# A change to a kernel

A Trainium2 kernel in raw Bass. Each change is traced through the code before it is run; then its result is given, and at the end why.

## The inputs

From the reference program:

~~~python
kernel_name = 'mk_sandwich_d2_jaxref_r8_d471f6'
~~~

The reference program's inputs, by name, type and shape:

~~~text
L0_attn_x: float32 [2, 1024, 128]
L0_attn_Wq: float32 [128, 128]
L0_attn_Wk: float32 [128, 128]
L0_attn_Wv: float32 [128, 128]
L0_attn_Wproj: float32 [128, 128]
L0_attn_bproj: float32 [128]
L0_attn_Wpre: float32 [128, 128]
L0_attn_bpre: float32 [128]
L0_attn_pi: float32 [1]
L0_ffn_router_weight: float32 [8, 128]
L0_ffn_ff_pre_act_weight: float32 [8, 512, 128]
L0_ffn_gate_weight: float32 [8, 512, 128]
L0_ffn_ff_post_act_weight: float32 [8, 128, 512]
L1_attn_Wq: float32 [128, 128]
L1_attn_Wk: float32 [32, 128]
L1_attn_Wv: float32 [32, 128]
L1_attn_Wo: float32 [128, 128]
L1_attn_E: float32 [255, 8]
L1_ffn_fc1_A: float32 [32, 128, 64]
L1_ffn_fc1_B: float32 [32, 64, 512]
L1_ffn_fc2_A: float32 [32, 512, 64]
L1_ffn_fc2_B: float32 [32, 64, 128]
L1_ffn_fc1_logits: float32 [32]
L1_ffn_fc2_logits: float32 [32]
~~~

## The kernel

This version passes the check below. Parts that the changes do not touch are left out, as marked.

~~~python
from contextlib import ExitStack, contextmanager
import concourse.bass as bass
from concourse import mybir
from concourse.alu_op_type import AluOpType as ALU
P = 128
B, N, C = 2, 1024, 128
TOK = B * N
NT = TOK // P
QT_N = N // P
H, DH = 16, 8
SPLIT = 3
KR = SPLIT * SPLIT * DH
E, DFF, TOPK = 8, 512, 2
CAP = -(-5 * TOK * TOPK // (4 * E))
FT = DFF // P
# ... lines 16 to 23 left out
BAND = 512
REL = 3 * P
GKV = 4
# ... lines 27 to 35 left out
SCORE_SCALE = DH ** -0.5
class Chain:
    def __init__(self, eng, sem):
        self.eng, self.sem, self.n = eng, sem, 0
    def __call__(self, ins):
        self.n += 1
        ins.then_inc(self.sem, 1)
        self.eng.wait_ge(self.sem, self.n)
class Phase:
    def __init__(self, nc, tag):
        self.nc, self.tag, self.ctx, self.sems = nc, tag, ExitStack(), []
    def sb(self, name, shape, dt=F32):
        return self.ctx.enter_context(self.nc.sbuf_tensor(f"{self.tag}_{name}", shape, dt))
    def pb(self, name, shape, dt=F32):
        return self.ctx.enter_context(self.nc.psum_tensor(f"{self.tag}_{name}", shape, dt))
    def sem(self, name):
        s = self.nc.alloc_semaphore(f"{self.tag}_{name}")
        self.sems.append(s)
        return s
@contextmanager
def phase(nc, tag):
    ph = Phase(nc, tag)
    yield ph
    nc.clear_and_free_semaphores(ph.sems)
    nc.all_engine_barrier()
    ph.ctx.close()
def spread(ap, shape):
    return ap.to_broadcast(shape)
def layer_norm(nc, tag, src, dst=None, add_to=None):
    with phase(nc, tag) as ph:
        normed = ph.sb("normed", [P, NT, C]) if dst is None else dst
        stats, agg = ph.sb("stats", [P, NT, 6]), ph.sb("agg", [P, NT, 2])
        var, rstd = ph.sb("var", [P, NT]), ph.sb("rstd", [P, NT])
        s_var, s_std, s_own = ph.sem("var"), ph.sem("std"), ph.sem("own")
        with nc.Block() as block:
            @block.vector
            def _(dve):
                own = Chain(dve, s_own)
                for t in range(NT):
                    last = nc.vector.bn_stats(stats[:, t, :], src[:, t, :])
# ... lines 76 to 79 left out
                nc.vector.tensor_scalar(var[:], agg[:, :, 1], EPS_LN, None, ALU.add).then_inc(s_var, 1)
                dve.wait_ge(s_std, 1)
                own(nc.vector.reciprocal(rstd[:], var[:]))
                for t in range(NT):
                    last = nc.vector.tensor_scalar(normed[:, t, :], src[:, t, :], agg[:, t, 0:1], rstd[:, t:t + 1],
                                                   ALU.subtract, ALU.mult)
                own(last)
                if add_to is not None:
                    own(nc.vector.tensor_tensor(add_to[:], add_to[:], normed[:], ALU.add))
            @block.scalar
# ... lines 90 to 103 stand in the diff
    kr, vw = nv * DH, wv.shape[1]
# ... lines 105 to 110 stand in the diff
        psK = ph.pb("psK", [P, 2, HN])
        psV = ph.pb("psV", [P, 2, QT_N // 2, P])
# ... lines 113 to 119 stand in the diff
            def _(pe):
                for n in range(QT_N):
                    last = nc.tensor.transpose(psT[:, n // 4, (n % 4) * P:(n % 4 + 1) * P], xn[:, b * QT_N + n, :], idf[:])
                    if n % 4 == 3:
                        last.then_inc(s_t, 1)
                for c in range(2):
                    pe.wait_ge(s_xT, c + 1)
                    nc.tensor.matmul(psQ[:, c, :], wq, xT[:, half(c)], start=True, stop=True).then_inc(s_q, 1)
                    nc.tensor.matmul(psK[0:kr, c, :], wk, xT[:, half(c)], start=True, stop=True).then_inc(s_k, 1)
                if pre:
                    for c in range(2):
                        nc.tensor.matmul(psT[:, c, :], pre[0][:], xT[:, half(c)], start=True, stop=True).then_inc(s_pm, 1)
                for n in range(QT_N):
                    last = nc.tensor.matmul(psV[:, n // 4, n % 4, 0:vw], xT[:, n * P:(n + 1) * P], wv, start=True, stop=True)
                    if n % 4 == 3:
                        last.then_inc(s_v, 1)
                if pre:
                    negpi, L = logits
                    pe.wait_ge(s_pre, 2)
                    for t in range(QT_N):
                        for c in range(2):
                            if t:
                                pe.wait_ge(s_odd if c else s_even, t)
                            nc.tensor.matmul(psT[:, c, :], pre[2][:, t * P:(t + 1) * P], pre[2][:, half(c)], start=True, stop=True).then_inc(s_l, 1)
            @block.scalar
            def _(act):
# ... lines 146 to 149 left out
                for c in range(2):
                    act.wait_ge(s_q, c + 1)
                    a(qparts[0][:, half(c)], psQ[:, c, :], ACT.Copy, scale=scale).then_inc(s_qhi, 1)
                    act.wait_ge(s_k, c + 1)
                    if far is None:
                        a(kparts[0][0:kr, half(c)], psK[0:kr, c, :], ACT.Copy).then_inc(s_khi, 1)
                    else:
                        a(kparts[0][0:kr, half(c)], psK[0:kr, c, :], ACT.Identity, bias=far[0:kr, 0:1]).then_inc(s_khi, 1)
                    act.wait_ge(s_qr, c + 1)
                    a(qparts[1][:, half(c)], rq[:, c, :], ACT.Copy).then_inc(s_qmid, 1)
                    act.wait_ge(s_kr, c + 1)
                    a(kparts[1][0:kr, half(c)], rk[0:kr, c, :], ACT.Copy).then_inc(s_kmid, 1)
                if pre:
                    for c in range(2):
                        act.wait_ge(s_pm, c + 1)
                        a(pre[2][:, half(c)], psT[:, c, :], ACT.Silu, bias=pre[1][:, 0:1]).then_inc(s_pre, 1)
                    negpi, L = logits
                    for t in range(QT_N):
                        act.wait_ge(s_l, 2 * t + 1)
                        a(L[:, t, 0:HN], psT[:, 0, :], ACT.Copy, scale=negpi[:, 0:1]).then_inc(s_even, 1)
            @block.vector
            def _(dve):
                v = nc.vector
                for c in range(2):
# ... lines 174 to 177 left out
                    if far is None:
                        v.tensor_tensor(rk[0:kr, c, :], psK[0:kr, c, :], kparts[0][0:kr, half(c)], ALU.subtract).then_inc(s_kr, 1)
                    else:
                        v.scalar_tensor_tensor(out=rk[0:kr, c, :], in0=psK[0:kr, c, :], scalar=far[0:kr, 0:1], in1=kparts[0][0:kr, half(c)],
                                               op0=ALU.add, op1=ALU.subtract).then_inc(s_kr, 1)
                    dve.wait_ge(s_qmid, c + 1)
                    v.tensor_tensor(qparts[2][:, half(c)], rq[:, c, :], qparts[1][:, half(c)], ALU.subtract).then_inc(s_qlo, 1)
                    dve.wait_ge(s_kmid, c + 1)
                    v.tensor_tensor(kparts[2][0:kr, half(c)], rk[0:kr, c, :], kparts[1][0:kr, half(c)], ALU.subtract).then_inc(s_klo, 1)
                for c in range(2):
                    dve.wait_ge(s_v, c + 1)
                    v.tensor_copy(V[:, 4 * c:4 * c + 4, :, 0:DH], psV[:, c, :, 0:vw].rearrange("p t (g d) -> p t g d", d=DH))
                if pre:
                    negpi, L = logits
                    for t in range(QT_N):
                        dve.wait_ge(s_l, 2 * t + 2)
                        v.tensor_scalar(L[:, t, HN:N], psT[:, 1, :], negpi[:, 0:1], None, ALU.mult).then_inc(s_odd, 1)
            @block.gpsimd
            def _(pool):
                nc.gpsimd.memset(V[:, :, :, DH:DH + 1], 1.0).then_inc(s_one, 1)
                pool.wait_ge(s_one, 1)
            @block.sync
# ... lines 200 to 218 stand in the diff
                        k_rows(i, knear[1], s_rest)
def attend_quads(nc, tag, b, QT, KT, V, L, attn, con, s_near, s_rest):
    QUADS, J, GRP = H // 4, 4, 4
    NTILE = QT_N * J
    W = DH + 1
    idf, fold = con["idf"], con["fold4"]
    with phase(nc, tag) as ph:
        Z = ph.sb("Z", [P, J, N])
        Pt = ph.sb("Pt", [P, 2, J, N])
        m = ph.sb("m", [P, J])
        touch = ph.sb("touch", [P, 3, J])
        Vh = ph.sb("Vh", [P, QT_N, J, 32])
        Os = ph.sb("Os", [P, GRP * P])
        rz = ph.sb("rz", [P, GRP, J])
        psS = ph.pb("psS", [P, 2, N])
        psT = ph.pb("psT", [P, 2, N // 2])
        psO = ph.pb("psO", [P, GRP * P])
        psF = ph.pb("psF", [P, GRP, P])
        (s_s, s_z, s_sub, s_t, s_exp, s_pv, s_vh, s_os, s_f, s_rz, s_div, s_clear) = (
            ph.sem(n) for n in "s z sub t exp pv vh os f rz div clear".split())
        with nc.Block() as block:
            @block.tensor
            def _(pe):
# ... lines 242 to 249 left out
                def values(hq, qt, first):
                    g = hq * QT_N + qt
                    pe.wait_ge(s_exp, (g + 1) * J * 2)
                    if qt == 0:
                        pe.wait_ge(s_vh, hq + 1)
                    if qt == GRP or (qt == 0 and not first):
                        pe.wait_ge(s_os, hq * 2 + qt // GRP)
# ... lines 257 to 261 left out
                def to_rows(hq, o, first=False):
# ... lines 263 to 265 left out
                    for t in range(GRP):
                        last = nc.tensor.matmul(psF[:, t, 0:J * W], Os[:, t * P:(t + 1) * P], fold[:], start=True, stop=True)
                    last.then_inc(s_f, 1)
                def quad(hq, first=False, final=False):
                    for i in range(NTILE):
# ... lines 271 to 273 left out
                        for half in range(2):
                            if not (first and i == 0):
                                pe.wait_ge(s_exp, u * 2 + (half - 1))
                            for k in range(4):
                                kt = half * 4 + k
                                last = nc.tensor.transpose(psT[:, half, k * P:(k + 1) * P], Z[:, j, kt * P:(kt + 1) * P], idf[:])
                            last.then_inc(s_t, 1)
                        if i + 3 < NTILE:
# ... lines 282 to 288 stand in the diff
                        elif j == 1 and not first:
                            values(hq - 1, QT_N - 1, False)
                        if qt == 5 and j == 1:
# ... lines 292 to 298 stand in the diff
                with pe.Fori(1, QUADS - 1) as hq:
                    quad(hq)
                quad(QUADS - 1, final=True)
                values(QUADS - 1, QT_N - 1, False)
                to_rows(QUADS - 1, 1)
            @block.vector
            def _(dve):
                def divide(hq, o):
                    dve.wait_ge(s_f, hq * 2 + (o + 1))
                    rows = psF[:, :, 0:J * W].rearrange("p t (j d) -> p t j d", d=W)
                    nc.vector.reciprocal(rz[:], rows[:, :, :, DH]).then_inc(s_rz, 1)
                    dve.wait_ge(s_rz, hq * 2 + (o + 1))
                    out = attn[:, b * QT_N + o * GRP:b * QT_N + (o + 1) * GRP, bass.ts(hq, J * DH)]
                    nc.vector.tensor_tensor(out.rearrange("p t (j d) -> p t j d", d=DH), rows[:, :, :, 0:DH],
                                            spread(rz[:].unsqueeze(3), [P, GRP, J, DH]), ALU.mult).then_inc(s_div, 1)
# ... lines 314 to 330 left out
            def _(pool):
                nc.gpsimd.memset(Vh[:], 0.0).then_inc(s_clear, 1)
                pool.wait_ge(s_clear, 1)
                def quad(hq, first=False):
                    for i in range(NTILE):
# ... lines 336 to 339 left out
                        if i == 4:
# ... lines 341 to 343 left out
                            nc.gpsimd.tensor_copy(Vh[:, :, :, 0:W], V[:, :, bass.ds(hq * J, J), :]).then_inc(s_vh, 1)
# ... lines 345 to 348 left out
            def _(act):
                def copy_out(hq, o, first=False):
                    act.wait_ge(s_pv, hq * QT_N + (o + 1) * GRP)
                    if not first:
                        act.wait_ge(s_f, hq * 2 + o)
                    nc.scalar.activation(Os[:], psO[:], ACT.Copy).then_inc(s_os, 1)
                def quad(hq, first=False):
                    for i in range(NTILE):
# ... lines 357 to 364 left out
                        for half in range(2):
                            act.wait_ge(s_t, u * 2 + (half + 1))
                            nc.scalar.activation(Pt[:, qt % 2, j, half * (N // 2):(half + 1) * (N // 2)], psT[:, half, :], ACT.Exp).then_inc(s_exp, 1)
                quad(0, first=True)
# ... lines 369 to 376 stand in the diff
    idf, idb, fold = con["idf"], con["idb"], con["fold4"]
    lo = lambda qt: max(qt - 1, 0) * P
    hi = lambda qt: min(qt + 2, QT_N) * P
    band = lambda qt: [kt for kt in range(QT_N) if lo(qt) <= kt * P < hi(qt)]
    off = lambda qt: [kt for kt in range(QT_N) if kt not in band(qt)]
    order = lambda qt: band(qt) + off(qt)
# ... lines 383 to 385 left out
    def pieces(qt):
        found, at = [], 0
        for var, k0, k1 in ((1, lo(qt), N), (0, 0, lo(qt))):
            while k0 < k1:
                width = min(k1 - k0, 512 - at % 512)
                found.append((var, k0, width, at))
                k0, at = k0 + width, at + width
        return found
    with phase(nc, tag) as ph:
        rows = ph.sb("rows", [P, 4, REL])
        A = ph.sb("A", [P, AR, BW])
        Zb = ph.sb("Zb", [P, ZR, J, BW])
        mm = ph.sb("mm", [P, AR, 2])
        m = ph.sb("m", [P, ZR, J])
        neg = ph.sb("neg", [P, ZR, J])
        left = ph.sb("left", [P, J])
# ... lines 402 to 408 stand in the diff
        psT = ph.pb("psT", [P, RR, J * P])
        psO = ph.pb("psO", [P, GRP * P])
        (s_rel, s_rows, s_s, s_h, s_m, s_sub, s_mp, s_mt, s_me, s_u, s_exp, s_pv, s_os, s_f, s_rz, s_div, s_clear, s_vh, s_small) = (
            ph.sem(n) for n in "rel rows s h m sub mp mt me u exp pv os f rz div clear vh small".split())
# ... lines 413 to 419 stand in the diff
                held = {}
                def take(n, user):
                    kind, count = held.get(n % RR, ("", 0))
                    held[n % RR] = user
                    if kind == "unit":
                        pe.wait_ge(s_exp, count)
                    if kind == "rel":
                        pe.wait_ge(s_rows, count)
                    if kind == "extra":
                        G = count
                        if G + 1 < GROUPS:
                            pe.wait_ge(s_me, G + 2)
                        if G % 4 == 1 and G > 4:
# ... lines 433 to 456 stand in the diff
                        if i == 0:
                            pe.wait_ge(s_sub, (G + 1) * J)
                        for j in range(J):
                            last = nc.tensor.transpose(out[:, j * P:(j + 1) * P], Zb[:, G % ZR, j, kt * P - lo(qt):(kt + 1) * P - lo(qt)], idf[:])
                            if j == J - 1:
                                last.then_inc(s_u, 1)
                            if j < len(ahead):
                                scores(G + 2, i // 2, ahead[j])
                        return
# ... lines 466 to 485 stand in the diff
                    pe.wait_ge(s_mp, G + 1)
                    nc.tensor.transpose(out[0:SPLIT * J, 0:P // 2].bitcast(BF16), mp[:, G % ZR].rearrange("p s j -> p (s j)"), idb[:]).then_inc(s_mt, 1)
                def to_rows(c, out):
                    pe.wait_ge(s_os, c + 1)
                    for t in range(GRP):
                        last = nc.tensor.matmul(out[:, 256 + t * 64:256 + t * 64 + J * W], Os[:, t * P:(t + 1) * P], fold[:], start=True, stop=True)
                    last.then_inc(s_f, 1)
                for G in range(-3, GROUPS):
                    for i in range(QT_N):
                        ahead = []
                        if 0 <= G + 2 < GROUPS:
# ... lines 497 to 503 left out
                        if i % 2:
                            if G + 3 < GROUPS:
# ... lines 506 to 522 left out
            def _(dve):
                v = nc.vector
                def tile(G, j):
                    u, qt = G * J + j, G % QT_N
                    width = hi(qt) - lo(qt)
                    dve.wait_ge(s_bias[u % AR], 16 * (u // AR + 1))
                    if G >= ZR and j == 0:
                        dve.wait_ge(s_u, (G - ZR) * 8 + len(band((G - ZR) % QT_N)))
                    dve.wait_ge(s_s, u + 1)
                    v.reduce_max(mm[:, u % AR, 1:2], psS[:, u % 2, width:N], AX)
                    v.tensor_tensor_reduce(out=Zb[:, G % ZR, j, 0:width], in0=psS[:, u % 2, 0:width], in1=A[:, u % AR, 0:width], scale=1.0,
# ... lines 534 to 540 left out
                def max_rows(G):
                    dve.wait_ge(s_mt, G + 1)
                    if G >= 2:
                        dve.wait_ge(s_md[G % 2], 48 * (G // 2))
                    v.tensor_copy(mr[0:SPLIT * J, G % 2, :], psT[0:SPLIT * J, extra_item(G - 1) % RR, 0:P // 2].bitcast(BF16)).then_inc(s_me, 1)
                def copy_out(c):
                    dve.wait_ge(s_pv, (c + 1) * GRP * 8)
                    if c:
                        dve.wait_ge(s_f, c)
                    v.tensor_copy(Os[:], psO[:]).then_inc(s_os, 1)
                def divide(c, n):
                    dve.wait_ge(s_f, c + 1)
# ... lines 553 to 559 stand in the diff
                for G in range(-2, GROUPS):
                    for j in range(J):
                        if G + 2 < GROUPS:
                            tile(G + 2, j)
                            if j == J - 1:
                                group_max(G + 2)
                        if j == 0 and G > 0 and G % GRP == 0:
                            copy_out(G // GRP - 1)
                        if j == 1:
                            if G >= -1 and G + 1 < GROUPS:
# ... lines 570 to 572 left out
                copy_out(GROUPS // GRP - 1)
                divide(GROUPS // GRP - 1, extra_item(GROUPS))
            @block.gpsimd
            def _(pool):
                g = nc.gpsimd
# ... lines 578 to 585 stand in the diff
                    if G >= ZR:
                        pool.wait_ge(s_mt, G - ZR + 1)
                    own(g.tensor_scalar(neg[:, z, :], m[:, z, :], -1.0, None, ALU.mult))
                    own(g.tensor_copy(mp[:, z, 0, :], neg[:, z, :]))
# ... lines 590 to 598 left out
            def _(act):
                def gather(G, j):
                    u = G * J + j
                    act.wait_ge(s_rel, u + 1)
                    if u >= 4:
                        act.wait_ge(s_wr[u % 4], 16 * (u // 4))
                    nc.scalar.activation(rows[:, u % 4, :], psT[:, rel_item(G - 3, j) % RR, 0:REL], ACT.Copy).then_inc(s_rows, 1)
                for G in range(-3, GROUPS):
                    for i in range(QT_N):
                        if G >= 0:
                            q = G * 8 + i
                            act.wait_ge(s_u, q + 1)
                            if q >= PR:
                                act.wait_ge(s_pv, q - PR + 1)
                            nc.scalar.activation(Pt[:, q % PR, :], psT[:, unit_item(G, i) % RR, :], ACT.Exp).then_inc(s_exp, 1)
                        if i % 2 and G + 3 < GROUPS:
# ... lines 615 to 622 stand in the diff
                    if u >= QT_N:
                        sp.wait_ge(s_bias[u % AR], 16 * (u // AR))
                    sp.dma_start(scratch[u % QT_N][:, 0:REL], rows[:, u % 4, :]).then_inc(s_wr[u % 4], 16)
                def fetch(u):
                    qt = (u // J) % QT_N
                    sp.wait_ge(s_wr[u % 4], 16 * (u // 4 + 1))
                    if u >= AR:
                        sp.wait_ge(s_h, u - AR + 1)
                    src = scratch[u % QT_N]
# ... lines 632 to 649 stand in the diff
                            fetch(u - 1)
                for i in range(AR):
                    sp.wait_ge(s_bias[i], 16 * (TILES // AR))
                for i in range(2):
                    sp.wait_ge(s_md[i], 48 * (GROUPS // 2))
def output_projection(nc, tag, attn, w, y, idf, residual=None, bias=None):
    with phase(nc, tag) as ph:
        aT = ph.sb("aT", [P, 2, CH])
        psT = ph.pb("psT", [P, 2, CH])
        psY = ph.pb("psY", [P, 2, TC, C])
        s_t, s_aT, s_y, s_out, s_own = (ph.sem(n) for n in "t aT y out own".split())
        with nc.Block() as block:
            @block.tensor
            def _(pe):
                for g in range(NCH + 1):
                    if g < NCH:
                        for t in range(TC):
                            last = nc.tensor.transpose(psT[:, g % 2, t * P:(t + 1) * P], attn[:, g * TC + t, :], idf[:])
# ... lines 668 to 695 left out
def to_columns(nc, tag, xn, hT, idf, router=None, logits=None):
    with phase(nc, tag) as ph:
        psT = ph.pb("psT", [P, 2, CH])
        psL = ph.pb("psL", [P, NT, E])
        s_t, s_h, s_l, s_done = (ph.sem(n) for n in "t h l done".split())
        with nc.Block() as block:
# ... lines 702 to 715 left out
            def _(act):
                for g in range(NCH):
                    act.wait_ge(s_t, g + 1)
                    nc.scalar.activation(hT[:, g * CH:(g + 1) * CH], psT[:, g % 2, :], ACT.Copy).then_inc(s_h, 1)
            if router is not None:
                @block.vector
                def _(dve):
                    dve.wait_ge(s_l, 1)
                    nc.vector.tensor_copy(logits[:], psL[:]).then_inc(s_done, 1)
def sparse_experts(nc, tag, logits, xr, y, con, wp, wg, wo, W1, W2, primitives, logit_rows, logit_all, xin, ydr, s_init):
    full = [P, NT, E]
    flat = "p t e -> p (t e)"
    with phase(nc, tag) as ph:
# ... lines 729 to 743 left out
        (A1, s_a1), (B1, s_b1), (A2, s_a2), (B2, s_b2) = (
            (ph.sb(n, [P, KT_C, cols]), ph.sem(n)) for n, cols in (("A1", C), ("B1", DFF), ("A2", DFF), ("B2", C)))
# ... lines 746 to 754 left out
        psO = ph.pb("psO", [P, 1024])
# ... lines 756 to 760 left out
        (s_own, s_exp, s_arg, s_wide, s_col, s_ok, s_n, s_thr, s_cmp, s_pre, s_kept, s_place) = (
            ph.sem(n) for n in "own exp arg wide col ok n thr cmp pre kept place".split())
        s_l, s_larg, s_lexp, s_sc, s_mm, s_w12 = (ph.sem(n) for n in "l larg lexp sc mm w12".split())
        s_idx, s_out, s_y = (ph.sem(n) for n in "idx out yl".split())
        s_w = [ph.sem("w0"), ph.sem("w1")]
        s_xe = [ph.sem(f"xe{i}") for i in range(3)]
        s_t, s_h, s_pg, s_sg, s_ye, s_o, s_oe, s_add = (ph.sem(n) for n in "t h pg sg ye o oe add".split())
        rev, jfac, onehot0, blk, sub, ones, sel16 = (con[n] for n in "rev jfac j blk below ones sel16".split())
        idf, dump, slot0, again = con["idf"], con["dump"], con["slot0"], con["again"]
# ... lines 770 to 774 left out
        with nc.Block() as block:
            @block.sync
            def _(sp):
                def weights(e):
                    s = e % 2
                    sp.dma_start(WP[:, s, :], wp[e]).then_inc(s_w[s], 16)
# ... lines 781 to 786 left out
                for dst, sem, src in ((A1, s_a1, primitives[0]), (B2, s_b2, primitives[3]), (B1, s_b1, primitives[1]), (A2, s_a2, primitives[2])):
                    sp.dma_start(dst[:], src.rearrange("(k p) n -> p k n", p=P)).then_inc(sem, 16)
# ... lines 789 to 803 left out
            def _(dve):
# ... lines 805 to 808 left out
                v.tensor_tensor(p[:], logits[:], ew(r), ALU.subtract).then_inc(s_arg, 1)
# ... lines 810 to 814 left out
                for k in range(TOPK):
                    one = pick[:, k]
# ... lines 817 to 830 left out
                v.tensor_copy(wide[:], spread(key[:].unsqueeze(3), [P, NT, E, HI])).then_inc(s_wide, 1)
# ... lines 832 to 858 left out
                v.tensor_copy(thrw[:], spread(lo[:], [P, P])).then_inc(s_thr, 1)
# ... lines 860 to 901 left out
                v.tensor_tensor(lr[:], lr[:], spread(mx[:].unsqueeze(2), [P, 2, KT_C]), ALU.subtract).then_inc(s_larg, 1)
# ... lines 903 to 907 left out
                v.tensor_tensor(A1[:], A1[:], spread(lr[:, 0].unsqueeze(2), [P, KT_C, C]), ALU.mult).then_inc(s_sc, 1)
                dve.wait_ge(s_b2, 16)
                v.tensor_tensor(B2[:], B2[:], spread(lr[:, 1].unsqueeze(2), [P, KT_C, C]), ALU.mult).then_inc(s_sc, 1)
                dve.wait_ge(s_mm, 1)
                v.tensor_copy(W1[:], ps1).then_inc(s_w12, 1)
                dve.wait_ge(s_mm, 2)
                v.tensor_copy(W2[:], ps2).then_inc(s_w12, 1)
                def scale(e):
# ... lines 916 to 918 left out
                    v.tensor_tensor(oe[:, e % 2], psO[:, 0:CAP].rearrange("p (j c) -> p j c", c=C),
                                    spread(xe[:, e % 3, :, C + e:C + e + 1], [P, SLOTS, C]), ALU.mult).then_inc(s_oe, 1)
# ... lines 921 to 954 left out
            def _(pe):
# ... lines 956 to 974 left out
                nc.tensor.matmul(psR[:, 1, :], ones[:], eqb[:].rearrange(flat), start=True, stop=True).then_inc(s_pre, 1)
                pe.wait_ge(s_kept, 1)
                nc.tensor.matmul(psK[:, 0, :], sub[:], keptb[:].rearrange(flat), start=True, stop=True)
                nc.tensor.matmul(psK[:, 1, :], ones[:], keptb[:].rearrange(flat), start=True, stop=True).then_inc(s_place, 1)
# ... lines 979 to 1041 left out
def feed_forward(nc, tag, hT, W1, W2, y):
    with phase(nc, tag) as ph:
# ... lines 1044 to 1046 left out
        s_h, s_g, s_y, s_out = (ph.sem(n) for n in "h g y out".split())
        with nc.Block() as block:
            @block.tensor
            def _(pe):
                for c in range(NCH + 1):
# ... lines 1052 to 1058 left out
                    if c:
# ... lines 1060 to 1062 left out
                        for t in range(TC):
                            for f in range(FT):
                                last = nc.tensor.matmul(psY[:, (c - 1) % 2, t, :], g[:, (c - 1) % 2, f, t * P:(t + 1) * P], W2[:, f, :],
# ... lines 1066 to 1078 left out
                    dve.wait_ge(s_y, c + 1)
                    nc.vector.tensor_copy(y[:, c * TC:(c + 1) * TC, :], psY[:, c % 2]).then_inc(s_out, 1)
def sandwich(nc: bass.Bass, x, wqkv0, wpre, bpre, wproj, bproj, pi, router, moe_pre, moe_gate, moe_post,
             wqkv1, wo1, far, band, a1, b1, a2, b2, logit_rows, logit_all, con_f, out):
# ... lines 1083 to 1090 stand in the diff
    W1, W2 = sb("W1", [P, DFF]), sb("W2", [P, FT, C])
    idf, idb = sb("idf", [P, P]), sb("idb", [P, P], BF16)
    blk, below, ones = sb("blk", [P, P]), sb("below", [P, P], BF16), sb("ones", [P, P], BF16)
    cf = sb("cf", [P, 3 + E + E + DH + 1])
    place, placei, again = sb("place", [P, 1 + E]), sb("placei", [P, 1 + E], U32), sb("again", [P, E, NT])
    fold4 = sb("fold4", [P, 4 * (DH + 1)])
    con = {"idf": idf, "idb": idb, "fold4": fold4, "blk": blk, "below": below, "ones": ones, "j": cf[:, 0:1], "jfac": cf[:, 1:3],
# ... lines 1098 to 1100 left out
    xin = nc.dram_tensor("expert_rows", (E * CAP + P, XC), F32, kind="Internal").ap()
    ydr = nc.dram_tensor("token_sums", (TOK + CAP, C), F32, kind="Internal").ap()
# ... lines 1103 to 1105 left out
    with phase(nc, "load") as ph:
        s_x, s_c, s_id, s_fold = ph.sem("x"), ph.sem("c"), ph.sem("id"), ph.sem("fold")
        with nc.Block() as block:
# ... lines 1109 to 1115 left out
            def _(dve):
# ... lines 1117 to 1120 left out
                for j in range(4):
                    v.tensor_copy(fold4[32 * j:32 * j + 32, j * (DH + 1):(j + 1) * (DH + 1)], con["fold"][32 * j:32 * j + 32, :]).then_inc(s_fold, 1)
# ... lines 1123 to 1155 left out
    with phase(nc, "a0") as ph:
        xn = ph.sb("xn", [P, NT, C])
        w, wp, wo = ph.sb("w", [P, 3 * C]), ph.sb("wp", [P, C]), ph.sb("wo", [P, C])
        bp, bo, npi = ph.sb("bp", [P, 1]), ph.sb("bo", [P, C]), ph.sb("npi", [P, 1])
        s_in, s_pi = ph.sem("in"), ph.sem("pi")
        with nc.Block() as block:
            @block.sync
            def _(sp):
                for dst, src in ((w, wqkv0), (wp, wpre), (wo, wproj), (bp, bpre), (bo, bproj), (npi, pi)):
                    sp.dma_start(dst[:], src).then_inc(s_in, 16)
                sp.dma_start(xin[0:E * CAP].rearrange("(e p j) c -> p e (j c)", e=E, j=SLOTS),
                             spread(zp[:].rearrange("p j c -> p (j c)").unsqueeze(1), [P, E, SLOTS * XC])).then_inc(s_init, 16)
                sp.dma_start(ydr.rearrange("(a p) c -> p a c", p=P), spread(zp[:, 0:1, 0:C], [P, (TOK + CAP) // P, C])).then_inc(s_init, 16)
                sp.wait_ge(s_in, 96)
            @block.vector
            def _(dve):
                dve.wait_ge(s_in, 96)
                nc.vector.tensor_scalar(npi[:], npi[:], -(C ** -0.5), None, ALU.mult).then_inc(s_pi, 1)
                dve.wait_ge(s_pi, 1)
        layer_norm(nc, "n0", X, dst=xn)
        for b in range(B):
            with phase(nc, f"a0b{b}") as pb_:
                QT, KT = pb_.sb("QT", [P, H, N], BF16), pb_.sb("KT", [P, H, N], BF16)
                V = pb_.sb("V", [P, QT_N, H, DH + 1])
# ... lines 1180 to 1189 stand in the diff
    with phase(nc, "e") as ph:
        xr = ph.sb("xr", [P, NT, XC])
        xn = xr[:, :, 0:C]
        logits = ph.sb("logits", [P, NT, E])
        s_ids = ph.sem("ids")
# ... lines 1195 to 1199 left out
        layer_norm(nc, "n1", X, dst=xn)
        to_columns(nc, "c1", xn, hT, idf, router=rt, logits=logits)
        sparse_experts(nc, "x1", logits, xr, y, con, moe_pre, moe_gate, moe_post, W1, W2, (a1, b1, a2, b2), logit_rows, logit_all,
                       xin, ydr, s_init)
        layer_norm(nc, "m1", y, add_to=X)
    with phase(nc, "a1") as ph:
        xn = hT[:].rearrange("p (t c) -> p t c", c=C)
        w, wo = ph.sb("w", [P, wqkv1.shape[1]]), ph.sb("wo", [P, C])
        wk2, kb = ph.sb("wk2", [P, 2 * GKV * DH]), ph.sb("kb", [P, 1])
        eb, ef = ph.sb("eb", [P, BAND // P, DH]), ph.sb("ef", [P, DH])
        ebp = ph.sb("ebp", [P, SPLIT, BAND // P, DH], BF16)
        ebx = ph.sb("ebx", [P, BAND // P, SPLIT, SPLIT, DH], BF16)
        EBT = ph.sb("EBT", [P, BAND], BF16)
        with phase(nc, "band") as pw:
            psB = pw.pb("psB", [P, BAND // P, P], BF16)
            s_in, s_own, s_x, s_t = (pw.sem(n) for n in "in own x t".split())
            with nc.Block() as block:
                @block.sync
                def _(sp):
                    for dst, src in ((eb[:], band.rearrange("(t p) d -> p t d", p=P)), (w[:], wqkv1), (wo[:], wo1),
                                     (ef[:], far[:, GKV * DH:GKV * DH + DH]),
                                     (scratch.rearrange("q p c -> p q c")[:, :, REL:BAND], spread(zp[:, 0:1, 0:BAND - REL], [P, QT_N, BAND - REL]))):
                        sp.dma_start(dst, src).then_inc(s_in, 16)
                    for k in range(GKV):
                        sp.dma_start(kb[k * 2 * DH:(k + 1) * 2 * DH, :], far[0, :].rearrange("(a g d) -> g a d", a=2, d=DH)[k].unsqueeze(2)).then_inc(s_in, 16)
                    sp.wait_ge(s_in, 16 * 9)
                @block.vector
                def _(dve):
                    own = Chain(dve, s_own)
                    dve.wait_ge(s_in, 16 * 9)
                    own(nc.vector.tensor_tensor(eb[:], eb[:], spread(ef[:].unsqueeze(1), [P, BAND // P, DH]), ALU.subtract))
                    own(nc.vector.tensor_copy(wk2[:].rearrange("p (g a d) -> p g a d", a=2, d=DH),
                                              spread(w[:, C:C + GKV * DH].rearrange("p (g d) -> p g d", d=DH).unsqueeze(2), [P, GKV, 2, DH])))
                    for i in range(SPLIT):
                        own(nc.vector.tensor_copy(ebp[:, i], eb[:]))
# ... lines 1235 to 1241 stand in the diff
                @block.tensor
                def _(pe):
                    pe.wait_ge(s_x, 1)
                    for t in range(BAND // P):
# ... lines 1246 to 1261 stand in the diff
        xn = ph.sb("xn", [P, NT, C])
        layer_norm(nc, "n3", X, dst=xn)
        to_columns(nc, "c3", xn, hT, idf)
        feed_forward(nc, "g3", hT, W1, W2, y)
        layer_norm(nc, "m3", y, add_to=X)
    with phase(nc, "store") as ph:
        s_out = ph.sem("out")
# ... lines 1269 to 1274 left out
def kernel(**inputs):
# ... lines 1276 to 1281 left out
    last = rel.shape[0] - 1
    band = rel[np.clip(255 - np.arange(BAND), -(last // 2), last // 2) + last // 2]
    groups = a["L1_attn_Wk"].shape[0] // heads
    far = np.concatenate([np.tile(rel[last], groups), np.tile(rel[0], groups)])
# ... lines 1286 to 1298 left out
    ins = {
# ... lines 1300 to 1325 left out
~~~

## The check

Each version is built for the chip and then run in the instruction-level simulator with its race detector on. The run must end, and the outputs must be finite and agree with the reference within bounds. A version can fail by a data race, a semaphore race, a deadlock, NaN or inf, wrong values, a read of memory that it has not written, or a refusal by the build. The simulator fills memory that was never written with NaN and refuses most reads of bytes that still belong to an earlier tile.

## Change 1, to the kernel above

~~~diff
--- before.py
+++ after.py
@@ -90,14 +90,15 @@
             def _(act):
                 act.wait_ge(s_var, 1)
                 nc.scalar.activation(var[:], var[:], ACT.Sqrt).then_inc(s_std, 1)
-def query_rows(eng, QT, qd, i, hs):
-    src = qd[i].rearrange("(d h) n -> d (h n)", d=DH)[:, hs.start * N:hs.stop * N]
-    return eng.dma_start(QT[i * SPLIT * DH:(i + 1) * SPLIT * DH, hs, :].rearrange("p h n -> p (h n)"),
-                         spread(src.unsqueeze(0), [SPLIT, DH, (hs.stop - hs.start) * N]))
-def key_rows(eng, KT, kd, i, vs, nv):
-    src = kd[:, 0:nv * DH, :].rearrange("j (d v) n -> j d (v n)", d=DH)[:, :, vs.start * N:vs.stop * N]
-    return eng.dma_start(KT[i * SPLIT * DH:(i + 1) * SPLIT * DH, vs, :].rearrange("p v n -> p (v n)"), src)
-def project(nc, tag, b, xn, wq, wk, wv, QT, KT, V, idf, qparts, kparts, qd, kd, s_near, s_rest, scale, far=None, pre=None, logits=None):
+def query_rows(eng, QT, qd, j, hs):
+    src = qd.rearrange("i (d h) n -> (i d) (h n)", d=DH)[:, hs.start * N:hs.stop * N]
+    return eng.dma_start(QT[j * SPLIT * DH:(j + 1) * SPLIT * DH, hs, :].rearrange("p h n -> p (h n)"), src)
+def key_rows(eng, KT, kd, j, i, vs, nv):
+    src = kd[j, 0:nv * DH, :].rearrange("(d v) n -> d (v n)", d=DH)[:, vs.start * N:vs.stop * N]
+    r = (j * SPLIT + i) * DH
+    return eng.dma_start(KT[r:r + DH, vs, :].rearrange("p v n -> p (v n)"), src)
+def project(nc, tag, b, xn, wq, wk, wv, QT, KT, V, idf, qd, kd, s_near, s_rest, scale, far=None, pre=None, logits=None,
+            s_parts=None, earlier=None):
     nv = wk.shape[1] // DH
     near = slice(0, 4), slice(4, H)
     knear = slice(0, nv // GKV), slice(nv // GKV, nv)
@@ -105,6 +106,8 @@
     HN = N // 2
     with phase(nc, tag) as ph:
         xT = ph.sb("xT", [P, N])
+        qp, kp = ph.sb("qp", [P, SPLIT, N], BF16), ph.sb("kp", [P, SPLIT, N], BF16)
+        qparts, kparts = [qp[:, i, :] for i in range(SPLIT)], [kp[:, i, :] for i in range(SPLIT)]
         rq, rk = ph.sb("rq", [P, 2, HN]), ph.sb("rk", [P, 2, HN])
         psT = ph.pb("psT", [P, 2, HN])
         psQ = ph.pb("psQ", [P, 2, HN])
@@ -113,7 +116,7 @@
         (s_t, s_xT, s_q, s_k, s_v, s_pm, s_pre, s_l, s_even, s_odd, s_one) = (
             ph.sem(n) for n in "t xT q k v pm pre l even odd one".split())
         s_qhi, s_qr, s_qmid, s_qlo, s_khi, s_kr, s_kmid, s_klo = (ph.sem(n) for n in "qhi qr qmid qlo khi kr kmid klo".split())
-        s_qd, s_kd = ph.sem("qd"), ph.sem("kd")
+        s_qd, s_kd = (s_parts, s_parts) if s_parts else (ph.sem("qd"), ph.sem("kd"))
         half = lambda c: slice(c * HN, (c + 1) * HN)
         with nc.Block() as block:
             @block.tensor
@@ -200,19 +203,26 @@
             def _(sp):
                 def q_rows(i, hs, done):
                     query_rows(sp, QT, qd, i, hs).then_inc(done, 16)
-                def k_rows(i, vs, done):
-                    key_rows(sp, KT, kd, i, vs, nv).then_inc(done, 16)
+                def k_rows(j, vs, done):
+                    for i in range(SPLIT):
+                        key_rows(sp, KT, kd, j, i, vs, nv).then_inc(done, 16)
+                if earlier:
+                    for j in range(SPLIT):
+                        query_rows(sp, earlier[0], earlier[2], j, near[1]).then_inc(s_rest, 16)
+                        for i in range(SPLIT):
+                            key_rows(sp, earlier[1], earlier[3], j, i, knear[1], nv).then_inc(s_rest, 16)
                 for i, (s_qp, s_kp) in enumerate(((s_qhi, s_khi), (s_qmid, s_kmid), (s_qlo, s_klo))):
                     sp.wait_ge(s_qp, 2)
                     sp.dma_start(qd[i].rearrange("(d h) n -> h d n", d=DH), qparts[i]).then_inc(s_qd, 16)
                     sp.wait_ge(s_kp, 2)
                     sp.dma_start(kd[i, 0:kr, :].rearrange("(d v) n -> v d n", d=DH), kparts[i][0:kr, :]).then_inc(s_kd, 16)
-                sp.wait_ge(s_qd, 16 * SPLIT)
-                for i in range(SPLIT):
-                    q_rows(i, near[0], s_near)
-                sp.wait_ge(s_kd, 16 * SPLIT)
-                for i in range(SPLIT):
-                    k_rows(i, knear[0], s_near)
+                if s_near:
+                    sp.wait_ge(s_qd, 16 * SPLIT)
+                    for i in range(SPLIT):
+                        q_rows(i, near[0], s_near)
+                    sp.wait_ge(s_kd, 16 * SPLIT)
+                    for i in range(SPLIT):
+                        k_rows(i, knear[0], s_near)
                 if far is None:
                     for i in range(SPLIT):
                         q_rows(i, near[1], s_rest)
@@ -282,7 +292,7 @@
                             scores(hq, i + 3, u + 3)
                         elif not final:
                             if first and i + 3 == NTILE:
-                                pe.wait_ge(s_rest, 16 * 2 * SPLIT)
+                                pe.wait_ge(s_rest, 16 * (SPLIT + SPLIT * SPLIT))
                             scores(hq + 1, i + 3 - NTILE, u + 3)
                         if j == 1 and qt:
                             values(hq, qt - 1, first)
@@ -292,7 +302,7 @@
                             to_rows(hq, 0, first)
                         if qt == 1 and j == 1 and not first:
                             to_rows(hq - 1, 1)
-                pe.wait_ge(s_near, 16 * 2 * SPLIT)
+                pe.wait_ge(s_near, 16 * (SPLIT + SPLIT * SPLIT))
                 for i in range(3):
                     scores(0, i, i)
                 quad(0, first=True)
@@ -369,8 +379,10 @@
                 with act.Fori(1, QUADS) as hq:
                     quad(hq)
                 copy_out(QUADS - 1, 1)
-def attend_direct(nc, tag, b, QT, KT, V, attn, con, EBT, scratch, s_near, s_rest, qd, kd):
-    GROUPS, J, GRP = (H // 4) * QT_N, 4, 4
+def attend_direct(nc, tag, QT, KT, V, attn, con, EBT, scratch, qd, kd, s_near, s_rest, s_parts):
+    PB, J, GRP = (H // 4) * QT_N, 4, 4
+    GROUPS = B * PB
+    NQ, NK = SPLIT * H // J, SPLIT * SPLIT
     TILES = GROUPS * J
     W, BW, KM = DH + 1, 3 * P, KR + SPLIT
     ZR, AR, PR, RR = 3, 8, 6, 3
@@ -402,7 +414,7 @@
         mp = ph.sb("mp", [P, ZR, SPLIT, J], BF16)
         mr = ph.sb("mr", [P, 2, P], BF16)
         Pt = ph.sb("Pt", [P, PR, J * P])
-        Vh = ph.sb("Vh", [P, QT_N, GKV, 32])
+        Vh = ph.sb("Vh", [P, B, QT_N, GKV, 32])
         Os = ph.sb("Os", [P, GRP * P])
         rz = ph.sb("rz", [P, GRP, J])
         psS = ph.pb("psS", [P, 2, N])
@@ -413,7 +425,7 @@
         s_wr = [ph.sem(f"wr{i}") for i in range(4)]
         s_bias = [ph.sem(f"bias{i}") for i in range(AR)]
         s_md = [ph.sem("md0"), ph.sem("md1")]
-        s_one = ph.sem("one")
+        s_one, s_load = ph.sem("one"), ph.sem("load")
         with nc.Block() as block:
             @block.tensor
             def _(pe):
@@ -433,24 +445,26 @@
                             pe.wait_ge(s_div, G // 4)
                     return psT[:, n % RR, :]
                 def relative(G, j):
-                    u, hq, qt = G * J + j, G // QT_N, G % QT_N
+                    u, b, hq, qt = G * J + j, G // PB, G % PB // QT_N, G % QT_N
                     if u == 0:
-                        pe.wait_ge(s_near, 16 * 2 * SPLIT)
-                    if hq == 1 and qt == 0 and j == 0:
-                        pe.wait_ge(s_rest, 16 * 2 * SPLIT)
+                        pe.wait_ge(s_near, 16 * (SPLIT + SPLIT * SPLIT))
+                    if G == QT_N and j == 0:
+                        pe.wait_ge(s_rest, 16 * (SPLIT + SPLIT * SPLIT))
+                    if G == PB and j == 0:
+                        pe.wait_ge(s_load, 16 * (NQ + NK))
                     out = take(rel_item(G - 3, j), ("rel", u + 1))
-                    nc.tensor.matmul(out[:, 0:REL], QT[0:KR, hq * J + j, qt * P:(qt + 1) * P], EBT[0:KR, 0:REL], start=True, stop=True).then_inc(s_rel, 1)
+                    nc.tensor.matmul(out[:, 0:REL], QT[0:KR, b, hq * J + j, qt * P:(qt + 1) * P], EBT[0:KR, 0:REL], start=True, stop=True).then_inc(s_rel, 1)
                 def scores(G, j, part):
-                    u, hq, qt = G * J + j, G // QT_N, G % QT_N
+                    u, b, hq, qt = G * J + j, G // PB, G % PB // QT_N, G % QT_N
                     if part == 0 and u >= 2:
                         pe.wait_ge(s_h, u - 1)
                     var, k0, width, at = pieces(qt)[part]
-                    ins = nc.tensor.matmul(psS[:, u % 2, at:at + width], QT[0:KR, hq * J + j, qt * P:(qt + 1) * P],
-                                           KT[0:KR, hq * 2 + var, k0:k0 + width], start=True, stop=True)
+                    ins = nc.tensor.matmul(psS[:, u % 2, at:at + width], QT[0:KR, b, hq * J + j, qt * P:(qt + 1) * P],
+                                           KT[0:KR, b, hq * 2 + var, k0:k0 + width], start=True, stop=True)
                     if part == len(pieces(qt)) - 1:
                         ins.then_inc(s_s, 1)
                 def unit(G, i, ahead):
-                    hq, qt = G // QT_N, G % QT_N
+                    b, hq, qt = G // PB, G % PB // QT_N, G % QT_N
                     kt = order(qt)[i]
                     out = take(unit_item(G, i), ("unit", G * 8 + i + 1))
                     if kt in band(qt):
@@ -466,20 +480,20 @@
                     if kt == off(qt)[0]:
                         pe.wait_ge(s_md[G % 2], 48 * (G // 2 + 1))
                     var = 0 if kt * P < lo(qt) else 1
-                    nc.tensor.matmul(out, KT[0:KM, hq * 2 + var, kt * P:(kt + 1) * P],
-                                     QT[0:KM, hq * J:(hq + 1) * J, qt * P:(qt + 1) * P], start=True, stop=True).then_inc(s_u, 1)
+                    nc.tensor.matmul(out, KT[0:KM, b, hq * 2 + var, kt * P:(kt + 1) * P],
+                                     QT[0:KM, b, hq * J:(hq + 1) * J, qt * P:(qt + 1) * P], start=True, stop=True).then_inc(s_u, 1)
                     for part in ahead:
                         scores(G + 2, i // 2, part)
                 def values(G, i):
-                    hq, qt = G // QT_N, G % QT_N
+                    b, hq, qt = G // PB, G % PB // QT_N, G % QT_N
                     q = G * 8 + i
                     if q == 0:
-                        pe.wait_ge(s_vh, GKV)
+                        pe.wait_ge(s_vh, B * GKV)
                     if i == 0 and G and G % GRP == 0:
                         pe.wait_ge(s_os, G // GRP)
                     pe.wait_ge(s_exp, q + 1)
                     for j in range(J):
-                        last = nc.tensor.matmul(psO[32 * j:32 * j + 32, (qt % GRP) * P:(qt % GRP + 1) * P], Vh[:, order(qt)[i], hq, :],
+                        last = nc.tensor.matmul(psO[32 * j:32 * j + 32, (qt % GRP) * P:(qt % GRP + 1) * P], Vh[:, b, order(qt)[i], hq, :],
                                                 Pt[:, q % PR, j * P:(j + 1) * P], start=i == 0, stop=i == QT_N - 1)
                     last.then_inc(s_pv, 1)
                 def turn_max(G, out):
@@ -553,7 +567,7 @@
                     got = psT[:, n % RR, 256:512].rearrange("p (t k) -> p t k", t=GRP)[:, :, 0:J * W].rearrange("p t (j d) -> p t j d", d=W)
                     v.reciprocal(rz[:], got[:, :, :, DH]).then_inc(s_rz, 1)
                     dve.wait_ge(s_rz, c + 1)
-                    hq, o = c // 2, c % 2
+                    b, hq, o = c // 8, c % 8 // 2, c % 2
                     out = attn[:, b * QT_N + o * GRP:b * QT_N + (o + 1) * GRP, hq * J * DH:(hq + 1) * J * DH]
                     v.tensor_tensor(out.rearrange("p t (j d) -> p t j d", d=DH), got[:, :, :, 0:DH],
                                     spread(rz[:].unsqueeze(3), [P, GRP, J, DH]), ALU.mult).then_inc(s_div, 1)
@@ -578,8 +592,9 @@
                 own = Chain(pool, s_small)
                 g.memset(Vh[:], 0.0).then_inc(s_clear, 1)
                 pool.wait_ge(s_clear, 1)
-                for k in range(GKV):
-                    g.tensor_copy(Vh[:, :, k, 0:W], V[:, :, k, :]).then_inc(s_vh, 1)
+                for b in range(B):
+                    for k in range(GKV):
+                        g.tensor_copy(Vh[:, b, :, k, 0:W], V[:, b, :, k, :]).then_inc(s_vh, 1)
                 for G in range(GROUPS):
                     qt, z = G % QT_N, G % ZR
                     pool.wait_ge(s_m, G + 1)
@@ -615,8 +630,8 @@
                             gather(G + 3, i // 2)
             @block.sync
             def _(sp):
-                sp.dma_start(KT[KR:KM, :, :].rearrange("p a n -> p (a n)").rearrange("p (r n) -> p r n", n=P),
-                             spread(con["ones"][0:SPLIT, :].unsqueeze(1), [SPLIT, 2 * GKV * QT_N, P])).then_inc(s_one, 16)
+                sp.dma_start(KT[KR:KM].rearrange("p b a n -> p (b a n)").rearrange("p (r n) -> p r n", n=P),
+                             spread(con["ones"][0:SPLIT, :].unsqueeze(1), [SPLIT, B * 2 * GKV * QT_N, P])).then_inc(s_one, 16)
                 sp.wait_ge(s_one, 16)
                 def store(u):
                     sp.wait_ge(s_rows, u + 1)
@@ -632,18 +647,23 @@
                     skew = bass.AP(src.tensor, src.offset + 255 - P * (qt - lo(qt) // P), [[BAND - 1, P], [1, hi(qt) - lo(qt)]])
                     sp.dma_start(A[:, u % AR, 0:hi(qt) - lo(qt)], skew).then_inc(s_bias[u % AR], 16)
                 def max_rows(G):
-                    hq, qt = G // QT_N, G % QT_N
+                    b, hq, qt = G // PB, G % PB // QT_N, G % QT_N
                     sp.wait_ge(s_me, G + 1)
                     for s in range(SPLIT):
-                        sp.dma_start(QT[KR + s:KR + s + 1, hq * J:(hq + 1) * J, qt * P:(qt + 1) * P], mr[s * J:(s + 1) * J, G % 2, :]).then_inc(s_md[G % 2], 16)
+                        sp.dma_start(QT[KR + s:KR + s + 1, b, hq * J:(hq + 1) * J, qt * P:(qt + 1) * P], mr[s * J:(s + 1) * J, G % 2, :]).then_inc(s_md[G % 2], 16)
                 for G in range(-3, GROUPS):
                     for j in range(J):
                         u = (G + 3) * J + j
                         if j == 2 and 0 <= G + 1 < GROUPS:
                             max_rows(G + 1)
-                        if j == 3 and 0 <= G < SPLIT:
-                            query_rows(sp, QT, qd, G, slice(4, H)).then_inc(s_rest, 16)
-                            key_rows(sp, KT, kd, G, slice(2, 2 * GKV), 2 * GKV).then_inc(s_rest, 16)
+                        if j == 3 and 4 <= G < 4 + NQ:
+                            n = G - 4
+                            if n == 0:
+                                sp.wait_ge(s_parts, 16 * 2 * SPLIT)
+                            query_rows(sp, QT[:, 1], qd[1], n // 4, slice(n % 4 * J, (n % 4 + 1) * J)).then_inc(s_load, 16)
+                        if j == 3 and 4 + NQ <= G < 4 + NQ + NK:
+                            n = G - 4 - NQ
+                            key_rows(sp, KT[:, 1], kd[1], n // SPLIT, n % SPLIT, slice(0, 2 * GKV), 2 * GKV).then_inc(s_load, 16)
                         if u < TILES:
                             store(u)
                         if 1 <= u < TILES + 1:
@@ -1083,8 +1103,8 @@
     keep = ExitStack()
     sb = lambda name, shape, dt=F32: keep.enter_context(nc.sbuf_tensor(name, shape, dt))
     scratch = nc.dram_tensor("relative_rows", (QT_N, P, BAND), F32, kind="Internal").ap()
-    qd = nc.dram_tensor("query_parts", (SPLIT, P, N), BF16, kind="Internal").ap()
-    kd = nc.dram_tensor("key_parts", (SPLIT, P, N), BF16, kind="Internal").ap()
+    qd = nc.dram_tensor("query_parts", (B, SPLIT, P, N), BF16, kind="Internal").ap()
+    kd = nc.dram_tensor("key_parts", (B, SPLIT, P, N), BF16, kind="Internal").ap()
     x_rows = x.rearrange("(t p) c -> p t c", p=P)
     out_rows = out.rearrange("(t p) c -> p t c", p=P)
     X, y, hT = sb("X", [P, NT, C]), sb("y", [P, NT, C]), sb("hT", [P, TOK])
@@ -1180,10 +1200,7 @@
                 L = pb_.sb("L", [P, QT_N, N])
                 preT = pb_.sb("preT", [P, N])
                 s_near, s_rest = pb_.sem("near"), pb_.sem("rest")
-                spare = hT[:].bitcast(BF16)
-                spare = [spare[:, i * N:(i + 1) * N] for i in range(4)] + [W1[:].bitcast(BF16), W2[:].rearrange("p f c -> p (f c)").bitcast(BF16)]
-                project(nc, f"p0{b}", b, xn, w[:, 0:C], w[:, C:2 * C], w[:, 2 * C:3 * C], QT, KT, V, idf, spare[0:3], spare[3:6],
-                        qd, kd, s_near, s_rest, -SCORE_SCALE, pre=(wp, bp, preT), logits=(npi, L))
+                project(nc, f"p0{b}", b, xn, w[:, 0:C], w[:, C:2 * C], w[:, 2 * C:3 * C], QT, KT, V, idf, qd[b], kd[b], s_near, s_rest, -SCORE_SCALE, pre=(wp, bp, preT), logits=(npi, L))
                 attend_quads(nc, f"t0{b}", b, QT, KT, V, L, y, con, s_near, s_rest)
         output_projection(nc, "o0", y, wo, y, idf, residual=xn, bias=bo)
         layer_norm(nc, "m0", y, add_to=X)
@@ -1235,7 +1252,7 @@
                         if i < SPLIT - 1:
                             own(nc.vector.tensor_tensor(eb[:], eb[:], ebp[:, i], ALU.subtract))
                     for j in range(SPLIT):
-                        last = nc.vector.tensor_copy(ebx[:, :, :, j], spread(ebp[:, j].unsqueeze(2), [P, BAND // P, SPLIT, DH]))
+                        last = nc.vector.tensor_copy(ebx[:, :, j], spread(ebp[:, j].unsqueeze(2), [P, BAND // P, SPLIT, DH]))
                     last.then_inc(s_x, 1)
                     dve.wait_ge(s_t, 1)
                     own(nc.vector.tensor_copy(EBT[0:KR, :], psB[0:KR].rearrange("p t k -> p (t k)")))
@@ -1246,16 +1263,15 @@
                         last = nc.tensor.transpose(psB[0:KR, t, :], ebx[:, t].rearrange("p i j d -> p (i j d)"), idb[:])
                     last.then_inc(s_t, 1)
         layer_norm(nc, "n2", X, dst=xn)
-        for b in range(B):
-            with phase(nc, f"a1b{b}") as pb_:
-                QT, KT = pb_.sb("QT", [P, H, N], BF16), pb_.sb("KT", [P, 2 * GKV, N], BF16)
-                V = pb_.sb("V", [P, QT_N, GKV, DH + 1])
-                qp, kp = pb_.sb("qp", [P, SPLIT, N], BF16), pb_.sb("kp", [P, SPLIT, N], BF16)
-                s_near, s_rest = pb_.sem("near"), pb_.sem("rest")
-                project(nc, f"p1{b}", b, xn, w[:, 0:C], wk2[:], w[:, C + GKV * DH:C + 2 * GKV * DH], QT, KT, V, idf,
-                        [qp[:, i, :] for i in range(SPLIT)], [kp[:, i, :] for i in range(SPLIT)],
-                        qd, kd, s_near, s_rest, SCORE_SCALE, far=kb)
-                attend_direct(nc, f"t1{b}", b, QT, KT, V, y, con, EBT, scratch, s_near, s_rest, qd, kd)
+        with phase(nc, "a1b") as pb_:
+            QT, KT = pb_.sb("QT", [P, B, H, N], BF16), pb_.sb("KT", [P, B, 2 * GKV, N], BF16)
+            V = pb_.sb("V", [P, B, QT_N, GKV, DH + 1])
+            s_near, s_rest, s_parts = pb_.sem("near"), pb_.sem("rest"), pb_.sem("parts")
+            wv = w[:, C + GKV * DH:C + 2 * GKV * DH]
+            project(nc, "p10", 0, xn, w[:, 0:C], wk2[:], wv, QT[:, 0], KT[:, 0], V[:, 0], idf, qd[0], kd[0], s_near, s_rest, SCORE_SCALE, far=kb)
+            project(nc, "p11", 1, xn, w[:, 0:C], wk2[:], wv, QT[:, 1], KT[:, 1], V[:, 1], idf, qd[1], kd[1], None, s_rest, SCORE_SCALE, far=kb,
+                    s_parts=s_parts, earlier=(QT[:, 0], KT[:, 0], qd[0], kd[0]))
+            attend_direct(nc, "t1", QT, KT, V, y, con, EBT, scratch, qd, kd, s_near, s_rest, s_parts)
         output_projection(nc, "o1", y, wo, y, idf)
         layer_norm(nc, "m2", y, add_to=X)
     with phase(nc, "f") as ph:
~~~

### Trace

1. The diff, hunk by hunk:
   - `query_rows`/`key_rows`: new row order in QT/KT, with one key DMA per (j,i).
   - `project`: `qp`/`kp` move into the project phase's SBUF. `s_qd`/`s_kd` may both become `s_parts`. `earlier` loads are added, and the near loads are guarded by `if s_near`.
   - `attend_quads`: two wait counts.
   - `attend_direct`: both batches in one call, a `b` index on QT, KT, V and Vh, and `s_load`, `s_parts`, `NQ`, `NK`.
   - `sandwich`: `qd`/`kd` gain B. Layer 0 loses `spare`. `ebx` row order changes. Layer 1 calls project twice, then attends once.

2. Row order. QT row (j*3+i)*8+d comes from `"i (d h) n -> (i d) (h n)"`. The stride of d is 16*N and of i is 128*N = 8*16*N, so the merge is uniform. The row holds query part i. KT row `(j * SPLIT + i) * DH` holds key part j. `ebx[:, :, j]` has shape [P,4,3,8], so after the transpose EBT row (j,i,d) holds band part j. All nine pairs meet once in each product. The values agree.

3. Counts for layer 0. Near: 3 query DMAs plus 3*3 key DMAs, 12*16 = 192. The wait is 16*(3+9) = 192. Rest is the same when `far is None`, through `k_rows`' inner loop. Closed.

4. Counts for layer 1. `p10` gives s_near 192. `p11` has `s_near` None and, through `earlier`, gives s_rest 3*16+9*16 = 192, which PE awaits at `G == QT_N`. The sources qd[0] and kd[0] were awaited in `p10` by `sp.wait_ge(s_qd, 48)` and `sp.wait_ge(s_kd, 48)`. Closed.

5. Second batch loads. NQ = 3*16/4 = 12, so G = 4..15; n=0 writes rows 0:24, heads 0:4, and n=11 rows 48:72, heads 12:16. NK = 9, so G = 16..24, n=8 being rows 64:72. s_load reaches 16*21 = 336. PE waits for it at relative(32, 0), issued in the G=29 trip, while the SP has issued the last load at G=24, so no cycle appears there. Scores for G=32 follow that relative on PE. `max_rows` writes rows 72..74 and the ones DMA writes KT rows 72..74, disjoint from rows 0..71. `s_parts` is awaited at 96, all six part stores, before qd[1] or kd[1] is read, so sharing one semaphore is harmless.

6. Indices. G runs 0..63. At G=37, b=1, hq=0, qt=5. In `divide`, c runs 0..15. c=9 gives b=1, hq=0, o=1, and c=15 gives b=1, hq=3, o=1. `Vh` gets 2*4 increments and `B * GKV` = 8 is awaited. GROUPS//2*48 on each s_md matches 32 groups of 3 DMAs. Closed.

7. Space in layer 1: QT 65536, KT 32768, V 2304 bytes. In attend, rows 6144, A 12288, Zb 18432, Vh 8192, Os 2048 and Pt at most 12288. With about 40 KiB of outer tensors this is near 200 KiB, under the usable 208 KiB by more than 5 KiB. No fault is shown.

8. Lifetime of `qp` and `kp`. Who reads them last? `sp.dma_start(qd[i]..., qparts[i]).then_inc(s_qd, 16)` and its key twin. In layer 0 and in `p10`, the waits for 48 on s_qd and s_kd inside `if s_near:` stand before the block ends, so those reads are over when `ph.ctx.close()` frees the bytes.

9. In `p11` the argument is `None`, so both waits are skipped. `far` is `kb`, so the `far is None` branch issues nothing either. The SP's stream ends with the six stores issued and no wait. The phase exit then runs `clear_and_free_semaphores(ph.sems)`, `all_engine_barrier()` and `ctx.close()`. s_parts belongs to the outer phase and is not in `ph.sems`. Does the barrier finish the DMAs? The Trainium skill on DMA (05-dma-engines) says that the ordering available to a kernel is the completion semaphore at its full increment. The barrier synchronises engines, and nothing printed makes it wait on s_parts.

10. What reuses those bytes? Relative to the phase base, `p11` holds xT 0..4095, qp 4096..10239, kp 10240..16383, then rq and rk. `attend_direct` starts at the same base: rows 0..6143, A 6144..18431. Thus qp's hi part (4096..6143) lies under rows slots 2 and 3, qp's lo part (8192..10239) under A slots 1 and 2, and kp's lo part (14336..16383) under A slots 5 and 6.

11. Does anything order the reuse? Gather u=2 writes rows slot 2 after `s_rel` 3, which depends on s_near, QT and EBT, never on s_parts. `fetch(1)` writes A slot 1 on the SP after s_wr, again without s_parts. The only `wait_ge(s_parts, 96)` is on the SP at G=4, while these writes begin at G=-3. Being on the same queue does not help: the skill says that completion is not FIFO per issuing engine, and the Activation write to rows is on another engine anyway. The stores' reads and the new tiles' writes are unordered.

12. Could the `earlier` loads or the near loads have the same defect? They touch QT, KT, qd and kd, all outliving project, and their semaphores are awaited by PE before use. That part closes. The base program kept `qp`/`kp` in the outer phase and also awaited the stores, so the hazard is new.

13. Weighing: numerics, counts and indices close. The hazard between the `p11` part stores and the first writes to `rows` and `A` is missing an edge on every schedule, and a race detector should report it even if the stores land early in time. Altered parts would show only later, as wrong values. The forecast is a data race at the start of `attend_direct`. The remaining doubt is whether the phase exit, whose barrier body is not printed, covers outstanding DMAs.

Verdict before the run: it fails with a data race (chance of passing: 14 in 100).

### Result

The version failed with a data race.

~~~text
RaceCondition: Single-core race (core 0)
WRITE(t1_rows) without proper synchronization with prior op READ(p11_qp) that updates a1b_parts to 16, but this WRITE only waited on a1b_parts >= 0 since its last clear or decrement (434 increments before that are not counted). The prior op is SDMA packets on HWDGE queue of SP (qSPDynamicHW) engines 0,1,2,3,4,5,6,7,8,9,10,11,12,13,14,15 (#149 on engine 0).
Prior Instruction I-10867 :  SP DMACopy wait:S[p11_qhi]>=2 out=[dt.bfloat16@query_parts_set+393216:[[1024, 16], [16384, 8], [1, 1024]]] in=[dt.bfloat16@p11_qp_set:[[3072, 128], [1, 1], [1, 1024]]] queue=qSPDynamicHW mode=Copy oob_is_err=True cce_op=AluOpType.bypass single_packet=False ant_dge_precooked=False  update:S[a1b_parts]+=16
Current Instruction I-19638 : ACT Activation wait:S[t1_rel]>=3 out=[dt.float32@t1_rows_set+768:[[1536, 128], [1, 384]]] in=[dt.float32@t1_psT_set:[[1536, 128], [1, 384]], 0, 1, 0] func=ActivationFunctionType.Copy  update:S[t1_rows]++1
Prior Instruction Traceback:
  File
~~~

## Trying a fix

Steps 9 to 11 found it: I-10867 reads `p11_qp` with `a1b_parts` += 16, and I-19638 writes `t1_rows` after only `t1_rel` >= 3. The SP must await all six stores inside `p11`; keeping `qp` and `kp` longer would cost 12 KiB that step 7's total lacks.

~~~diff
--- before.py
+++ after.py
@@ -224,4 +224,6 @@
                     for i in range(SPLIT):
                         k_rows(i, knear[0], s_near)
+                if s_parts:
+                    sp.wait_ge(s_parts, 16 * 2 * SPLIT)
                 if far is None:
                     for i in range(SPLIT):
~~~

Six stores give 96, the full count, so the SP reaches the phase barrier only after both parts tiles are read, and the barrier carries that order to Activation and to the later SP fetches. Layer 0 and `p10` pass no `s_parts` and stay unchanged. No space or count moves, and the later wait at G=4 is then already met. The remaining risk is a second fault in the joined 64 groups that this race hid. Chance of passing: 88 in 100.

The patched version passed the check.

The run confirms that a full-count wait at the end of `p11` cures the race; it was not run on a chip. It gives up overlapping the stores' tail with `attend_direct`. "The SP must await all six stores inside `p11`" is too strong: buffers in `pb_`, outliving the G=4 wait, would also close it. The 12 KiB shortage is unproven, since step 7's 40 KiB rests on left-out lines.

## Why change 1 failed

The deciding rule is in the Trainium skill's DMA page: a DMA's own semaphore shows that the transfer has finished only at its full completion increment. For a DMA on the SP's queue, as here, a barrier between engines carries that knowledge only once some engine's wait has shown it. In the kernel before the change, outer-phase buffers and unconditional waits for `16 * SPLIT` protected the stores. A chip could store altered parts for batch 1. The actual timing was not run.

The trace in hindsight. Step 9 decided it, by finding that both store waits vanish when `s_near` is None and that `s_parts` outlives the phase. Step 10's overlay and the missing edge that step 11 finds for `rows` then give the reported pair. Steps 9 and 10 hold. Step 11 holds for `rows` but not for `A`, and step 13 repeats the claim for `A`. `fetch` first waits for the full count of a scratch store. That store has 128 partitions on both sides, so it runs on all 16 engines of the SP's queue, behind the part stores. Within one ring a later packet's write comes after an earlier packet's read, so the full count on `s_wr` shows that the part stores have read `qp` and `kp` before `A` is written. The Activation write to `rows` has no such edge.

Recounted: 192, 96 and 336 for the waits, the slot bytes of `rows` and `A`, and the last trips c=15 and n=8.

The result settles step 13's doubt: the barrier did not cover the outstanding stores in the checker. The issue trip of `relative(32, 0)` in step 5 and the 40 KiB of outer tensors in step 7 rested on left-out lines. The patched version passes with the same indices and its other wait counts unchanged, which bears out steps 2 to 6.

To carry over. When a change moves a DMA's source buffer into a shorter phase, or makes its completion wait conditional, check for each call that a wait for the full count stands before the phase closes, that the buffer outlives that wait, or that every later write to its bytes is otherwise ordered after the DMA's reads.
